# A change to a kernel

A Trainium2 kernel in raw Bass. Each change is traced through the code before it is run; then its result is given, and at the end why.

## The inputs

From the reference program:

~~~python
kernel_name = 'mk_perceiver_d1_seqx_r2_f82b91'
~~~

The reference program's inputs, by name, type and shape:

~~~text
x: float32 [16, 64, 512]
ctx_1024: float32 [16, 1601, 512]
mask_1x1xSxS2_if1: int32 [1, 1, 64, 1601]
L0_xattn_w_q: float32 [512, 512]
L0_xattn_b_q: float32 [512]
L0_xattn_w_k: float32 [512, 512]
L0_xattn_b_k: float32 [512]
L0_xattn_w_v: float32 [512, 512]
L0_xattn_b_v: float32 [512]
L0_xattn_w_o: float32 [512, 512]
L0_xattn_b_o: float32 [512]
L0_attn_wq: float32 [512, 512]
L0_attn_bq: float32 [512]
L0_attn_wk: float32 [512, 512]
L0_attn_bk: float32 [512]
L0_attn_wv: float32 [512, 512]
L0_attn_bv: float32 [512]
L0_attn_wo: float32 [512, 512]
L0_attn_bo: float32 [512]
L0_attn_rot_cos: float32 [2048, 16]
L0_attn_rot_sin: float32 [2048, 16]
L0_ffn_w_gate: float32 [2048, 512]
L0_ffn_w_up: float32 [2048, 512]
L0_ffn_w_down: float32 [512, 2048]
~~~

## The kernel

This version passes the check below. Parts that the changes do not touch are left out, as marked.

~~~python
from contextlib import ExitStack
import numpy as np
import concourse.bass as bass
import concourse.mybir as mybir
P = 128
B, S, D = 16, 64, 512
H, DK = 16, 32
S2 = 1601
FF = 2048
NC = D // DK
FFN_W = FF * D // 128
KC = D // P
ROWS = B * S
RT = ROWS // P
GROUPS = [range(0, RT // 2), range(RT // 2, RT)]
G = D // P
PAIRS = H // 2
CH = -(-S2 // P)
S2P = S2 + S2 % 2
SB = 4
SW = -(-S2P // (2 * SB)) * 2
# ... lines 22 to 27 left out
TILE_COLS = [min(S2P, TILE_OFF[j] + P * TILE_CHUNKS[j]) - TILE_OFF[j] for j in range(TILES)]
# ... lines 29 to 46 left out
PARTS = (range(0, 8), range(8, CH))
BANK = 512
# ... lines 49 to 52 left out
QSCALE = float(DK) ** -0.5
# ... lines 54 to 60 left out
AX = mybir.AxisListType
def chunk_rows(c):
    return min(P, S2 - P * c)
class Ring:
    def __init__(self, banks, engines):
        self.banks, self.engines = banks, engines
    def bank(self, n):
# ... lines 68 to 70 left out
def build(nc, x, ctx, mask, xw_q, xb_q, xw_k, xb_k, xw_v, xb_v, xw_o, xb_o,
          aw_q, ab_q, aw_k, ab_k, aw_v, ab_v, aw_o, ab_o, rot_c, rot_s,
          w_gate, w_up, w_down, out):
    with ExitStack() as whole:
        def sem(name):
            return whole.enter_context(nc.semaphore(name))
        PS = whole.enter_context(nc.psum_tensor("PS", [P, 8, BANK], F32))
        base = -(-nc.sbuf_base // 32) * 32
        size = (nc.sbuf_usable_end - base) // 32 * 32
        whole.enter_context(nc.sbuf_tensor("slab", [P, size], mybir.dt.uint8))
        class Area:
            def __init__(self, start, end=size):
                self.at, self.end = start, end
            def put(self, name, shape, dt=F32):
                n = int(np.prod(shape[1:])) * (2 if dt == BF16 else 4)
                t = nc.alloc_sbuf_tensor_at(name, shape, dt, offset=base + self.at)
                self.at += -(-n // 32) * 32
                assert self.at <= self.end, (name, self.at, self.end)
                return t
        fixed = Area(0)
        ident = fixed.put("ident", [P, P])
# ... lines 92 to 106 left out
        v_sb = one.put("v_sb", [P, CH, D])
# ... lines 108 to 110 left out
        row_on = one.put("row_on", [P, S])
        q_now = one.put("q_now", [P, 2, HG, S])
# ... lines 113 to 115 left out
        bk_col, bv_col, bq_col, bq_neg = (one.put(n, [P, G]) for n in ("bk_col", "bv_col", "bq_col", "bq_neg"))
        turns_at = one.at
        held = 4 * CH * P
        prob = [Area(turns_at + held * (i + 1)).put(f"prob{i}", [P, CH * P]) for i in range(4)]
        probT = [Area(turns_at + held * i).put(f"probT{i}", [P, HG, CH, S]) for i in range(4)]
        after_turns = turns_at + 5 * held
        pre = Area(turns_at, after_turns)
        x_n = pre.put("x_n", [P, RT, D])
        w_raw = [pre.put(f"w_raw{i}", [P, KC, D]) for i in range(2)]
        rest = Area(after_turns)
        x_nT = rest.put("x_nT", [P, KC, ROWS])
        stat, mv = rest.put("stat", [P, RT, 6]), rest.put("mv", [P, RT, 2])
        rt_ = [rest.put(f"rt{i}", [P, RT]) for i in range(5)]
        two = Area(fixed.at, after_tiles)
        aw_at = two.at
        aw = {n: two.put("aw_" + n, [P, KC, D]) for n in ("xo", "v", "q", "k")}
        bias_at = two.at
        bias_rep = {n: two.put("bias_" + n, [P, D]) for n in ("xo", "v", "o")}
        bq_c, bk_c, bq_s = (two.put(n, [P, NC]) for n in ("bq_c", "bk_c", "bq_s"))
        rc, rs, qgain = (two.put(n, [P, 1]) for n in ("rc", "rs", "qgain"))
        rsq = two.put("rsq", [P, 2])
        st2, mv2 = two.put("st2", [P, RT, 6]), two.put("mv2", [P, RT, 2])
# ... lines 138 to 153 stand in the diff
        q2 = late.put("q2", [P, ROWS // 4, NC])
        k2_at = late.at
        k2 = late.put("k2", [P, ROWS // 4, NC])
        raw_at = late.at
        raw = late.put("raw", [P, FFN_W])
        tern_gate = late.put("tern_gate", [P, FFN_W], BF16)
# ... lines 160 to 167 stand in the diff
        tern_up = Area(h_sb_at, q2_at).put("tern_up", [P, FFN_W], BF16)
        tern_down = terns.put("tern_down", [P, FFN_W], BF16)
        o_sb = Area(featT_at).put("o_sb", [P, RT, D])
        oT = Area(k2_at, raw_at).put("oT", [P, KC, ROWS])
        h3 = Area(q2_at, k2_at).put("h3", [P, RT, D])
        small = Area(v2_at)
        hqT = small.put("hqT", [P, KC, ROWS], BF16)
        q_tmp = [small.put(f"q_tmp{i}", [P, D]) for i in range(2)]
        hq = [small.put(f"hq{i}", [P, D], BF16) for i in range(RT)]
        ffn = Area(raw_at, raw_at + 4 * FFN_W)
# ... lines 178 to 209 left out
        o_taken = sem("o_taken")
        FB0 = 4
        OB = 3
# ... lines 213 to 247 left out
        def pe_fill(pe, b, s, n, first=False):
# ... lines 249 to 255 left out
            bank = bank_of(s, n)
            if kind == "k":
                g = HG * (1 - s) + i
                gs = slice(g * P, (g + 1) * P)
                mm = split_products(pe, PS[:, bank, 0:TILE_COLS[j]], [
                    (wk_hi[:, k, gs], wk_lo[:, k, gs], c_hi[j][:, k, :], c_lo[j][:, k, :]) for k in range(KC)])
            else:
                m = chunk_rows(i)
                cs = slice((i - TILE_C0[j]) * P, (i - TILE_C0[j]) * P + m)
                mm = split_products(pe, PS[0:m, bank, :], [
                    (c_hi[j][:, k, cs], c_lo[j][:, k, cs], wv_hi[:, k, :], wv_lo[:, k, :]) for k in range(KC)])
            mm.then_inc(filled, 1)
        def pe_phase(pe, b, s, fills):
# ... lines 269 to 275 left out
            def scores(n):
                if n == 0:
                    pe.wait_ge(q_ready, per_batch(b, 2, s + 1))
                    pe.wait_ge(o_taken, per_batch(b, 2 * HG, HG * s + 1))
# ... lines 280 to 286 left out
                for i in range(4):
                    for h in range(HG):
                        rows = slice(DK * i, DK * i + DK)
                        mm = pe.matmul(PS[S * h:S * h + S, i, 0:SW], q_now[rows, s, h, :],
                                       kT[rows, HG * s + h, n * SW:(n + 1) * SW], start=True, stop=True)
                mm.then_inc(qk_done, 1)
            def turn(i):
# ... lines 294 to 299 left out
                for part in range(2):
                    for c in PARTS[part]:
                        for h in range(HG):
                            rows = slice(S * h, S * h + S)
                            at = (c - PARTS[part][0]) * S
                            mm = pe.transpose(PS[:, 2 * part + h, at:at + S], prob[i][rows, c * P:(c + 1) * P],
# ... lines 306 to 308 left out
            def weigh(h):
# ... lines 310 to 318 left out
                for c in range(CH):
                    m = chunk_rows(c)
                    for i in range(4):
                        mm = pe.matmul(PS[DK * i:DK * i + DK, OB, S * h:S * h + S],
# ... lines 323 to 351 left out
        def empty_fill(eng_name, eng, b, s, n, first=False):
# ... lines 353 to 357 left out
            if kind == "k":
# ... lines 359 to 362 left out
                if eng_name == "act":
                    ins = eng.activation(dst, src, ACT.Identity, bias=bk_col[:, g:g + 1])
                else:
                    ins = eng.tensor_scalar(dst, src, bk_col[:, g:g + 1], None, ALU.add)
            else:
# ... lines 368 to 370 left out
                ins = copy(eng_name, eng, v_sb[0:m, i, :], src[0:m, :])
# ... lines 372 to 429 left out
        def copy_q(dve, b, s):
            dve.tensor_tensor(q_now[:, s, :, :], featT[:, HG * s:HG * s + HG, bass.ds(b * S, S)],
                              row_on[:, :].unsqueeze(1).to_broadcast([P, HG, S]), ALU.mult).then_inc(q_ready, 1)
        def dve_phase(dve, b, s, fills, tiles, more):
# ... lines 434 to 448 left out
            def normalise(i):
                dve.wait_ge(exp_done, per_batch(b, 8, 4 * s + i + 1))
                dve.reciprocal(rinv[:, i:i + 1], rsum[:, i:i + 1]).then_inc(rinv_ready, 1)
                dve.wait_ge(rinv_ready, per_batch(b, 8, 4 * s + i + 1))
                dve.tensor_scalar(prob[i][:, 0:S2W], prob[i][:, 0:S2W], rinv[:, i:i + 1], None, ALU.mult).then_inc(prob_ready, 1)
            def take_outputs_of():
                dve.wait_ge(pv_done, per_batch(b, 2 * HG, HG * (s + 1) + 1))
                for h in range(HG):
                    g = HG * s + h
                    dve.tensor_scalar(featT[:, g, bass.ds(b * S, S)], PS[:, OB, S * h:S * h + S],
                                      bv_col[:, g:g + 1], None, ALU.add).then_inc(o_taken, 1)
# ... lines 460 to 494 left out
        def load_tile(sp, b, j):
# ... lines 496 to 498 left out
            sp.dma_start(c_raw[j][:, :, :], src).then_inc(c_loaded[j], 16)
        def empty_pre(name, eng, f):
# ... lines 501 to 505 left out
            if f[0] == "x":
                t = f[1]
                ins = copy(name, eng, x_nT[:, :, t * P:(t + 1) * P], src.rearrange("p (k c) -> p k c", k=KC))
            else:
                _, g, h = f
                dst = featT[:, g, h * BANK:(h + 1) * BANK]
                if name == "act":
                    eng.wait_ge(bias_ready, 1)
                    ins = eng.activation(dst, src, ACT.Identity, scale=-QSCALE, bias=bq_neg[:, g:g + 1])
                else:
                    ins = eng.tensor_scalar(dst, src, bq_col[:, g:g + 1], -QSCALE, ALU.add, ALU.mult)
            ins.then_inc(pre_emptied[name], 1)
        LN_STEPS = 7
        def layernorm_stats(dve, tiles, ready, src, stat, mv, r, step, sqrt_sem):
# ... lines 520 to 527 left out
            for t in tiles:
                ins = dve.bn_aggr(mv[:, t, :], stat[:, t, :])
            ins.then_inc(step, 1)
            dve.wait_ge(step, n + 1)
            dve.tensor_scalar(r[0][:, ts], mv[:, ts, 1], EPS, None, ALU.add).then_inc(step, 1)
            dve.wait_ge(sqrt_sem, group + 1)
            dve.reciprocal(r[2][:, ts], r[1][:, ts]).then_inc(step, 1)
            dve.wait_ge(step, n + 3)
            dve.tensor_tensor(r[3][:, ts], r[0][:, ts], r[2][:, ts], ALU.mult).then_inc(step, 1)
            dve.wait_ge(step, n + 4)
            dve.tensor_tensor(r[2][:, ts], r[1][:, ts], r[3][:, ts], ALU.add).then_inc(step, 1)
            dve.wait_ge(step, n + 5)
            dve.tensor_scalar(r[3][:, ts], r[2][:, ts], 0.5, None, ALU.mult).then_inc(step, 1)
            dve.wait_ge(step, n + 6)
            dve.reciprocal(r[4][:, ts], r[3][:, ts]).then_inc(step, 1)
            dve.wait_ge(step, n + 7)
        def layernorm_sqrt(act, tiles, r, step, sqrt_sem):
            before, group = tiles[0], tiles[0] // len(tiles)
            ts = slice(before, before + len(tiles))
# ... lines 547 to 549 left out
        xo_added = sem("xo_added")
        o_added = sem("o_added")
        filled2, filled3 = sem("filled2"), sem("filled3")
        emptied2 = {"act": sem("emptied2_act"), "dve": sem("emptied2_dve")}
        emptied3 = {"act": sem("emptied3_act"), "dve": sem("emptied3_dve")}
        ln2_step, ln2_sqrt, h_ready = sem("ln2_step"), sem("ln2_sqrt"), sem("h_ready")
# ... lines 556 to 566 stand in the diff
            sem(n) for n in ("wpart_ready", "wsum_ready", "wtot_ready", "wmean_step"))
        w_scaled, w_clamped, tern_ready = sem("w_scaled"), sem("w_clamped"), sem("tern_ready")
        ident_b_ready = sem("ident_b_ready")
        quant_step, rounded, quantised = (sem(n) for n in ("quant_step", "rounded", "quantised"))
        gquant_step, grounded, gquantised = (sem(n) for n in ("gquant_step", "grounded", "gquantised"))
        stored = sem("stored")
        SMALL_LOADS = [(bias_rep["xo"], xb_o), (bias_rep["v"], ab_v), (bias_rep["o"], ab_o), (bq_c, ab_q),
                       (bk_c, ab_k), (rc, rot_c), (rs, rot_s)]
# ... lines 575 to 581 stand in the diff
            + [("k", t, "dve") for t in range(NC // 2)]
        ring2 = Ring([0, 1, 2, 3], [f[2] for f in FILLS2])
        FILLS3 = [("o", t, "act") for t in range(RT)] + [("z", t, "dve") for t in range(RT)] \
            + [("x", t, "act") for t in GROUPS[0]]
        for t in range(RT + 1):
            parts = [[(w, (t, n), e) for w, e in (("gate", "act"), ("up", "dve"))] if t < RT else []
# ... lines 588 to 592 left out
            if t >= 1:
                FILLS3.append(("down", t - 1, "dve"))
            if t == 3:
                FILLS3 += [("x", i, "act") for i in GROUPS[1]]
        ring3 = Ring([4, 5, 6, 7, 0, 1, 2, 3], [f[2] for f in FILLS3])
        at2 = {f[:2]: n for n, f in enumerate(FILLS2)}
# ... lines 599 to 604 stand in the diff
                    prev = n - len(r.banks)
                    pe.wait_ge(em[r.engines[prev]], r.emptied(prev))
            def chunks4(psum, lhs, rhs):
                for k in range(KC):
                    mm = pe.matmul(psum, lhs(k), rhs(k), start=(k == 0), stop=(k == KC - 1))
                return mm
            pe.wait_ge(o_taken, B * G + 1)
            for n, (kind, t, _) in enumerate(FILLS2):
                ring_wait(ring2, emptied2, n)
                bank = PS[:, ring2.bank(n), :]
                rows = slice(t * P, (t + 1) * P)
                if kind == "y":
                    if t == 0:
                        pe.wait_ge(aw_loaded["xo"], 16)
                    mm = chunks4(bank, lambda k: featT[:, k, rows], lambda k: aw["xo"][:, k, :])
                elif kind == "h":
                    pe.wait_ge(h_ready, t + 1)
                    for k in range(KC):
                        mm = pe.transpose(bank[:, k * P:(k + 1) * P], h_sb[:, t, k * P:(k + 1) * P], ident[:, :])
                elif kind == "v":
                    if t == 0:
                        pe.wait_ge(aw_loaded["v"], 16)
                    if t in (GROUPS[0][0], GROUPS[1][0]):
                        pe.wait_ge(emptied2["act"], ring2.emptied(at2[("h", t + len(GROUPS[0]) - 1)]))
                    mm = chunks4(bank, lambda k: featT[:, k, rows], lambda k: aw["v"][:, k, :])
                else:
                    if t == 0:
                        pe.wait_ge(aw_loaded[kind], 16)
                    for half in range(2):
                        c = 2 * t + half
                        for k in range(KC):
                            for j in range(4):
                                mm = pe.matmul(bank[32 * j:32 * j + 32, half * 256:half * 256 + 256],
                                               aw[kind][:, k, DK * c:DK * c + DK],
                                               featT[:, k, j * 256:(j + 1) * 256],
                                               start=(k == 0), stop=(k == KC - 1))
# ... lines 641 to 684 stand in the diff
                    pe.wait_ge(shifted2, STEPS)
                    pe.wait_ge(pT2_ready, STEPS)
# ... lines 687 to 693 stand in the diff
                    if t == 0:
                        pe.wait_ge(aw_loaded["o"], 16)
                        pe.wait_ge(emptied3["act"], RT)
                    mm = chunks4(bank, lambda k: oT[:, k, t * P:(t + 1) * P], lambda k: aw_out[:, k, :])
                elif kind == "x":
                    if t == 0:
                        pe.wait_ge(ident_b_ready, 1)
                    pe.wait_ge(quantised, t + 1)
                    for k in range(KC):
                        mm = pe.transpose(bank.bitcast(BF16)[:, k * P:(k + 1) * P], hq[t][:, k * P:(k + 1) * P],
                                          ident_b[:, :])
                elif kind in ("gate", "up"):
# ... lines 706 to 711 left out
                    mm = chunks4(bank, lambda k: hqT[:, k, t * P:(t + 1) * P],
                                 lambda k: w[:, k * FF + i * BANK:k * FF + (i + 1) * BANK])
                elif kind == "g":
                    t, i = t
                    pe.wait_ge(gquantised, t + 1)
                    for c in range(8):
                        mm = pe.transpose(bank.bitcast(BF16)[:, c * P:(c + 1) * P],
                                          gq[t % 2][:, (8 * i + c) * P:(8 * i + c + 1) * P], ident_b[:, :])
                else:
# ... lines 721 to 723 left out
                    for c in range(FF // P):
                        mm = pe.matmul(bank, gqT[t % 2][:, c, :], tern_down[:, c * D:(c + 1) * D],
                                       start=(c == 0), stop=(c == FF // P - 1))
                mm.then_inc(filled3, 1)
        def act_tail(act):
# ... lines 729 to 736 left out
            def round_weights(i, q):
                act.wait_ge(wmean_step, 2 * i + 2)
                act.activation(quarter_of(raw, q), quarter_of(raw, q), ACT.Copy, scale=wscale[:, i:i + 1],
                               bias=MAGIC).then_inc(w_scaled, 1)
            for n, (kind, t, e) in enumerate(FILLS2):
# ... lines 742 to 745 left out
                if (kind, t) == ("q", 0):
                    for q in range(4):
                        round_weights(0, q)
                if e != "act":
                    continue
                src = PS[:, ring2.bank(n), :]
# ... lines 752 to 754 left out
                if kind == "h":
                    ins = act.activation(featT[:, :, t * P:(t + 1) * P], src.rearrange("p (k c) -> p k c", k=KC),
                                         ACT.Copy)
                else:
                    for half in range(2):
                        c = 2 * t + half
                        ins = act.activation(q2[:, :, c], src[:, half * 256:half * 256 + 256], ACT.Identity,
                                             scale=qgain[:, 0:1], bias=bq_s[:, c:c + 1])
                ins.then_inc(emptied2["act"], 1)
            for q in range(4):
                act.wait_ge(emptied2["act"], ring2.emptied(at2[("h", RT - 1)]))
                sum_weights(1, q)
            for q in range(4):
                round_weights(1, q)
            for st in range(STEPS + 1):
                if st < STEPS:
                    act.wait_ge(shifted2, st + 1)
                    act.activation(p2[st % 2][:, :, :], p2[st % 2][:, :, :], ACT.Exp).then_inc(exp2_done, 1)
                if st >= 1:
                    t = st - 1
# ... lines 775 to 787 stand in the diff
                if e != "act":
                    continue
                src = PS[:, ring3.bank(n), :]
                act.wait_ge(filled3, n + 1)
                if kind == "o":
                    ins = act.activation(oT[:, :, t * P:(t + 1) * P], src.rearrange("p (k c) -> p k c", k=KC), ACT.Copy)
                elif kind == "x":
                    ins = act.activation(hqT[:, :, t * P:(t + 1) * P],
                                         src.bitcast(BF16)[:, 0:D].rearrange("p (k c) -> p k c", k=KC), ACT.Copy)
                elif kind == "gate":
                    t, i = t
                    if t >= 2:
                        act.wait_ge(gquantised, t - 1)
                    ins = act.activation(gated[t % 2][:, i * BANK:(i + 1) * BANK], src, ACT.Silu,
                                         scale=dq_gate[:, t:t + 1])
                else:
                    t, i = t
# ... lines 805 to 817 stand in the diff
                pool.tensor_tensor(x_res[:, t, :], x_res[:, t, :], bias_rep["o"][:, :], ALU.add).then_inc(o_added, 1)
            def total(i):
# ... lines 820 to 842 stand in the diff
                dve.wait_ge(wpart_ready, 4 * i + 4)
                dve.tensor_reduce(wsum[:, i:i + 1], wpart[:, i, :], AX.X, ALU.add).then_inc(wsum_ready, 1)
            def mean_weight(i):
                dve.wait_ge(wtot_ready, i + 1)
                dve.tensor_scalar(wmean[:, i:i + 1], wtot[:, i:i + 1], 1.0 / (FF * D), 1e-5, ALU.mult,
                                  ALU.max).then_inc(wmean_step, 1)
                dve.wait_ge(wmean_step, 2 * i + 1)
                dve.reciprocal(wscale[:, i:i + 1], wmean[:, i:i + 1]).then_inc(wmean_step, 1)
            def clamp_weights(i, q):
                part = raw[:, q * FF:(q + 1) * FF]
                dve.wait_ge(w_scaled, 4 * i + q + 1)
                dve.tensor_scalar(part, part, MAGIC + 1.0, MAGIC - 1.0, ALU.min, ALU.max).then_inc(w_clamped, 1)
            def ternary(i, q):
                part = slice(q * FF, (q + 1) * FF)
                dve.wait_ge(w_clamped, 4 * i + q + 1)
                dve.tensor_scalar(terns_of[i][:, part], raw[:, part], -MAGIC, None, ALU.add).then_inc(tern_ready, 1)
            for n, (kind, t, e) in enumerate(FILLS2):
                if e != "dve":
                    continue
                src = PS[:, ring2.bank(n), :]
                if kind == "y":
                    dve.wait_ge(xo_added, t + 1)
                    dve.wait_ge(filled2, n + 1)
                    ins = dve.tensor_tensor(x_res[:, t, :], src, x_res[:, t, :], ALU.add)
                elif kind == "v":
                    if t >= 2:
                        dve.wait_ge(v_stored[t % 2], 16 * (t // 2))
                    dve.wait_ge(filled2, n + 1)
                    ins = dve.tensor_tensor(vst[t % 2][:, :], src, bias_rep["v"][:, :], ALU.add)
                else:
                    dve.wait_ge(filled2, n + 1)
                    for half in range(2):
                        c = 2 * t + half
                        ins = dve.tensor_scalar(k2[:, :, c], src[:, half * 256:half * 256 + 256],
                                                bk_c[:, c:c + 1], None, ALU.add)
                ins.then_inc(emptied2["dve"], 1)
                if (kind, t) == ("v", GROUPS[0][-1]):
                    total_weights(0)
                    mean_weight(0)
                if (kind, t) in (("v", RT - 1), ("k", 4)):
                    for q in range(4):
                        clamp_weights(int(kind == "k"), q)
                        ternary(int(kind == "k"), q)
                if (kind, t) == ("k", 2):
                    total_weights(1)
                    mean_weight(1)
                if kind == "y" and t in (GROUPS[0][-1], GROUPS[1][-1]):
                    tiles = GROUPS[t // len(GROUPS[0])]
                    layernorm_stats(dve, tiles, lambda t: dve.wait_ge(emptied2["dve"], t + 1), x_res, st2, mv2, r2,
                                    ln2_step, ln2_sqrt)
                    for i in tiles:
# ... lines 894 to 901 stand in the diff
                    dve.tensor_scalar(qgain[:, :], rsq[:, 0:1], rsq[:, 1:2], QSCALE, ALU.add,
# ... lines 903 to 950 stand in the diff
                for i in tiles:
                    dve.tensor_scalar(h3[:, i, :], x_res[:, i, :], mv2[:, i, 0:1], r2[4][:, i:i + 1],
                                      ALU.subtract, ALU.mult).then_inc(h3_ready, 1)
            def row_scales(tiles):
                before, group = tiles[0], tiles[0] // len(tiles)
                ts, base = slice(before, before + len(tiles)), 7 * group
                dve.wait_ge(h3_ready, before + len(tiles))
                dve.tensor_reduce(am[:, ts], h3[:, ts, :], AX.X, ALU.max,
# ... lines 959 to 962 left out
                dve.reciprocal(qs[:, ts], am[:, ts]).then_inc(quant_step, 1)
                dve.tensor_scalar(dq[:, ts], am[:, ts], 1.0 / 127.0, None, ALU.mult).then_inc(quant_step, 1)
                dve.wait_ge(quant_step, base + 4)
                dve.tensor_scalar(qs[:, ts], qs[:, ts], 127.0, None, ALU.mult).then_inc(quant_step, 1)
                dve.tensor_scalar(dq_gate[:, ts], dq[:, ts], wmean[:, 0:1], None, ALU.mult).then_inc(quant_step, 1)
                dve.tensor_scalar(dq_up[:, ts], dq[:, ts], wmean[:, 1:2], None, ALU.mult).then_inc(quant_step, 1)
                dve.wait_ge(quant_step, base + 7)
            def quantise(tiles):
                for i in tiles:
                    dve.tensor_scalar(q_tmp[i % 2][:, :], h3[:, i, :], qs[:, i:i + 1], MAGIC, ALU.mult,
                                      ALU.add).then_inc(rounded, 1)
                    dve.wait_ge(rounded, i + 1)
                    dve.tensor_scalar(hq[i][:, :], q_tmp[i % 2][:, :], -MAGIC, 127.0, ALU.add,
                                      ALU.min).then_inc(quantised, 1)
            for n, (kind, t, e) in enumerate(FILLS3):
                src = PS[:, ring3.bank(n), :]
# ... lines 979 to 982 left out
                if kind == "up" and t == (0, 0):
                    normalise3(GROUPS[1])
                if e != "dve":
                    continue
                if kind == "z":
# ... lines 988 to 993 stand in the diff
                    dve.wait_ge(emptied3["act"], ring3.emptied(at3[("gate", (t, i))]))
                    dve.wait_ge(filled3, n + 1)
                    dve.scalar_tensor_tensor(out=g, in0=src, scalar=dq_up[:, t:t + 1], in1=g, op0=ALU.mult,
                                             op1=ALU.mult).then_inc(emptied3["dve"], 1)
                    if i == FF // BANK - 1:
                        row = gated[t % 2][:, :]
                        dve.wait_ge(emptied3["dve"], ring3.emptied(n))
                        dve.tensor_reduce(am2[:, t:t + 1], row, AX.X, ALU.max,
# ... lines 1002 to 1006 left out
                        dve.reciprocal(qs2[:, t:t + 1], am2[:, t:t + 1]).then_inc(gquant_step, 1)
                        dve.tensor_scalar(dq2[:, t:t + 1], am2[:, t:t + 1], wmean[:, 2:3], 1.0 / 127.0, ALU.mult,
                                          ALU.mult).then_inc(gquant_step, 1)
                        dve.wait_ge(gquant_step, 4 * t + 4)
                        dve.tensor_scalar(qs2[:, t:t + 1], qs2[:, t:t + 1], 127.0, None, ALU.mult).then_inc(grounded, 1)
                        dve.wait_ge(grounded, 2 * t + 1)
                        dve.tensor_scalar(row, row, qs2[:, t:t + 1], MAGIC, ALU.mult, ALU.add).then_inc(grounded, 1)
# ... lines 1014 to 1016 left out
                        dve.tensor_scalar(gq[t % 2][:, :], row, -MAGIC, 127.0, ALU.add,
# ... lines 1018 to 1023 left out
                else:
                    dve.wait_ge(filled3, n + 1)
                    dve.scalar_tensor_tensor(out=x_res[:, t, :], in0=src, scalar=dq2[:, t:t + 1],
                                             in1=x_res[:, t, :], op0=ALU.mult, op1=ALU.add).then_inc(emptied3["dve"], 1)
        def sync_tail(sp):
            sp.wait_ge(filled, K_READ)
            sp.dma_start(x_res[:, :, :], x.rearrange("(t p) d -> p t d", p=P)).then_inc(x_loaded, 16)
            sp.wait_ge(filled, V_READ)
            for name, src in (("xo", xw_o), ("v", aw_v), ("q", aw_q), ("k", aw_k)):
                sp.dma_start(aw[name][:, :, :], src).then_inc(aw_loaded[name], 16)
            for dst, src in SMALL_LOADS:
                sp.dma_start(dst[:, :], src).then_inc(aw_loaded["small"], 16)
            sp.wait_ge(o_taken, B * G + 1)
            sp.dma_start(raw[:, :], w_gate).then_inc(raw_loaded[0], 16)
            sp.wait_ge(filled2, at2[("y", RT - 1)] + 1)
            sp.dma_start(aw_out[:, :, :], aw_o).then_inc(aw_loaded["o"], 16)
            v_rows = v_scratch.rearrange("(t p) d -> t p d", p=P)
            for t in range(RT):
                sp.wait_ge(emptied2["dve"], ring2.emptied(at2[("v", t)]))
# ... lines 1043 to 1055 stand in the diff
            out_rows = out.rearrange("(t p) d -> t p d", p=P)
            for t in range(RT):
                sp.wait_ge(emptied3["dve"], ring3.emptied(at3[("down", t)]))
                sp.dma_start(out_rows[t], x_res[:, t, :]).then_inc(stored, 16)
            sp.wait_ge(stored, 16 * RT)
        block = whole.enter_context(nc.Block())
        @block.sync
        def _(sp):
            sp.dma_start(w_raw[0][:, :, :], xw_k).then_inc(w_loaded[0], 16)
            load_tile(sp, 0, 2)
            for dst, src in ((bk_col, xb_k), (bv_col, xb_v), (bq_col, xb_q)):
                sp.dma_start(dst[:, :], src).then_inc(small_loaded, 16)
            sp.dma_start(x_n[:, :, :], x.rearrange("(t p) d -> p t d", p=P)).then_inc(x_loaded, 16)
            load_tile(sp, 0, 0)
            load_tile(sp, 0, 1)
            sp.dma_start(w_raw[1][:, :, :], xw_v).then_inc(w_loaded[1], 16)
            sp.wait_ge(w_lo_ready, 1)
            sp.wait_ge(w_hi_ready, 1)
            sp.dma_start(w_raw[0][:, :, :], xw_q).then_inc(w_loaded[0], 16)
            load_tile(sp, 0, 3)
            for half in range(2):
                sp.dma_start(nmask[64 * half:64 * half + 64, 0:S2].bitcast(I32), mask).then_inc(mask_loaded, 16)
            for b in range(B - 1):
                for j in TILE_ORDER:
                    sp.wait_ge(filled, fill_count(b, 0, TILE_LAST[j]))
                    load_tile(sp, b + 1, j)
            sync_tail(sp)
        @block.gpsimd
        def _(pool):
            pool.memset(ident[:, :], 0.0).then_inc(ident_zero, 1)
# ... lines 1086 to 1092 left out
            for i in range(4):
                ins = pool.memset(prob[i][:, S2W:CH * P], 0.0)
            ins.then_inc(pads_ready, 1)
            pool_tail(pool)
        @block.scalar
        def _(act):
# ... lines 1099 to 1127 left out
            act.activation(row_on[:, :], PS[:, OB, 0:S], ACT.Copy).then_inc(o_taken, 1)
# ... lines 1129 to 1135 left out
        def _(dve):
            def w_low(i, dst, hi):
                dve.wait_ge(w_hi_ready, i + 1)
                dve.tensor_tensor(dst[:, :, :], w_raw[i][:, :, :], hi[:, :, :].bitcast(F32),
                                  ALU.subtract).then_inc(w_lo_ready, 1)
# ... lines 1141 to 1145 left out
            def prepare_rows():
                layernorm_stats(dve, range(RT), lambda t: dve.wait_ge(x_loaded, 16), x_n, stat, mv, rt_,
                                ln_step, ln_sqrt)
                for t in range(RT):
                    dve.tensor_scalar(x_n[:, t, :], x_n[:, t, :], mv[:, t, 0:1], rt_[4][:, t:t + 1],
                                      ALU.subtract, ALU.mult).then_inc(x_normed, 1)
            def prepare_mask():
                dve.wait_ge(mask_loaded, 32)
                dve.tensor_scalar(nmask[:, 0:S2], nmask[:, 0:S2].bitcast(I32), 0.0, MASKED, ALU.is_equal,
                                  ALU.mult).then_inc(mask_step, 1)
                dve.wait_ge(mask_step, 1)
                dve.tensor_reduce(any_key[:, :], nmask[:, 0:S2], AX.X, ALU.min).then_inc(mask_step, 1)
# ... lines 1158 to 1161 left out
                dve.tensor_scalar(any_rep[:, :], any_rep[:, :], any_key[:, 0:1], None, ALU.mult).then_inc(capped, 1)
# ... lines 1163 to 1165 left out
            dve.tensor_scalar(bq_neg[:, :], bq_col[:, :], -QSCALE, None, ALU.mult).then_inc(bias_ready, 1)
# ... lines 1167 to 1192 left out
        def _(pe):
# ... lines 1194 to 1201 left out
            def turn_rows():
                for t in range(RT):
                    bank = pre_bank(pre_at[("x", t, 0)])
                    pe.wait_ge(x_normed, t + 1)
                    for k in range(KC):
                        mm = pe.transpose(PS[:, bank, k * P:(k + 1) * P], x_n[:, t, k * P:(k + 1) * P], ident[:, :])
                    mm.then_inc(pre_filled, 1)
            def queries(g):
                for h in range(2):
                    bank = pre_bank(pre_at[("q", g, h)])
# ... lines 1212 to 1215 left out
                    for k in range(KC):
                        mm = pe.matmul(PS[:, bank, :], w_raw[0][:, k, g * P:(g + 1) * P],
# ... lines 1218 to 1244 left out
def kernel(**inputs):
# ... lines 1246 to 1254 left out
    def rows(v):
# ... lines 1256 to 1284 left out
~~~

## The check

Each version is built for the chip and then run in the instruction-level simulator with its race detector on. The run must end, and the outputs must be finite and agree with the reference within bounds. A version can fail by a data race, a semaphore race, a deadlock, NaN or inf, wrong values, a read of memory that it has not written, or a refusal by the build. The simulator fills memory that was never written with NaN and refuses most reads of bytes that still belong to an earlier tile.

## Change 1, to the kernel above

~~~diff
--- before.py
+++ after.py
@@ -138,16 +138,12 @@
         r2 = [two.put(f"r2_{i}", [P, RT]) for i in range(5)]
         wpart = two.put("wpart", [P, 3, 4])
         wsum, wtot, wmean, wscale = (two.put(n, [P, 3]) for n in ("wsum", "wtot", "wmean", "wscale"))
-        quarter = two.put("quarter", [P, 4])
         ident_b = two.put("ident_b", [P, P], BF16)
         late = Area(two.at)
         aw_out = Area(aw_at).put("aw_out", [P, KC, D])
         v2_at = late.at
-        v2 = late.put("v2", [P, 2, 4, H, 2, DK])
-        kd_at = late.at
-        kd = [late.put(f"kd{i}", [P, 2, 2, 4, S]) for i in range(2)]
-        staging = Area(kd_at, late.at)
-        vst = [staging.put(f"vst{i}", [P, D]) for i in range(2)]
+        v2 = late.put("v2", [P, B, H // 2, DK + 1])
+        vst = [late.put(f"vst{i}", [P, D]) for i in range(2)]
         h_sb_at = late.at
         h_sb = late.put("h_sb", [P, RT, D])
         q2_at = late.at
@@ -160,8 +156,7 @@
         p2 = [Area(bias_at + i * 4 * D).put(f"p2_{i}", [P, 8, S]) for i in range(2)]
         over_v = Area(aw_at + 4 * KC * D, aw_at + 4 * KC * D * 2)
         pT2 = [over_v.put(f"pT2_{i}", [P, 4, P]) for i in range(2)]
-        m2, l2 = over_v.put("m2", [P, 2, 8]), over_v.put("l2", [P, 2, 8])
-        rl2 = over_v.put("rl2", [P, 2, H, 4])
+        m2, rl2 = (over_v.put(n, [P, 2, 8]) for n in ("m2", "rl2"))
         am, qs, dq, dq_gate, dq_up, am2, qs2, dq2 = (
             over_v.put(n, [P, RT]) for n in ("am", "qs", "dq", "dq_gate", "dq_up", "am2", "qs2", "dq2"))
         terns = Area(aw_at + 4 * KC * D * 2, aw_at + 4 * KC * D * 4)
@@ -556,11 +551,10 @@
         ln3_step, ln3_sqrt, h3_ready = sem("ln3_step"), sem("ln3_sqrt"), sem("h3_ready")
         gain_step = sem("gain_step")
         v_stored = [sem(f"v_stored{i}") for i in range(2)]
-        v2_zero = sem("v2_zero")
+        v2_ones = sem("v2_ones")
         v2_loaded = sem("v2_loaded")
-        quarter_ready, kd_ready = sem("quarter_ready"), sem("kd_ready")
-        s2_done, max2_ready, shifted2, exp2_done, sum2_ready, rl2_ready = (
-            sem(n) for n in ("s2_done", "max2_ready", "shifted2", "exp2_done", "sum2_ready", "rl2_ready"))
+        s2_done, max2_ready, shifted2, exp2_done, rl2_ready = (
+            sem(n) for n in ("s2_done", "max2_ready", "shifted2", "exp2_done", "rl2_ready"))
         turned2, pT2_ready, pv2_done, o2_taken = (sem(n) for n in ("turned2", "pT2_ready", "pv2_done", "o2_taken"))
         raw_loaded = [sem(f"raw_loaded_{n}") for n in ("gate", "up", "down")]
         wpart_ready, wsum_ready, wtot_ready, wmean_step = (
@@ -575,7 +569,7 @@
         SMALLS = len(SMALL_LOADS)
         v_scratch = nc.dram_tensor("v_scratch", [ROWS, D], F32).ap()
         RAW_WEIGHTS = (w_gate, w_up, w_down)
-        SUM_STEP, TOTAL_STEP, ROUND_STEP = 4, 8, 10
+        SUM_STEP, TOTAL_STEP = 4, 10
         FILLS2 = [("y", t, "dve") for t in range(RT)] \
             + [(kind, t, e) for group in GROUPS for kind, e in (("h", "act"), ("v", "dve")) for t in group] \
             + [("q", t, "act") for t in range(NC // 2)] \
@@ -599,6 +593,11 @@
         at3 = {f[:2]: n for n, f in enumerate(FILLS3)}
         V_READ = K_READ = fill_count(B - 1, 0, NF[0] - 1)
         STEPS = 2 * PAIRS
+        OCT = H // 2
+        def place(st):
+            pair, j = divmod(st, 4)
+            u, octet = divmod(pair, 2)
+            return u, octet, j
         def pe_tail(pe):
             def ring_wait(r, em, n):
                 if n >= len(r.banks):
@@ -641,44 +640,52 @@
                 mm.then_inc(filled2, 1)
             pe.wait_ge(emptied2["act"], ring2.engines.count("act"))
             pe.wait_ge(emptied2["dve"], ring2.engines.count("dve"))
-            for st in range(STEPS + 2):
-                if st < STEPS:
-                    u, hp = divmod(st, PAIRS)
-                    pe.wait_ge(kd_ready, st + 1)
-                    if st >= 2:
-                        pe.wait_ge(shifted2, st - 1)
-                    for hh in range(2):
+            def self_scores(m):
+                if m >= 2:
+                    pe.wait_ge(shifted2, 2 * m - 2)
+                u, octet, j0 = place(2 * m)
+                for hh in range(OCT):
+                    for j in (j0, j0 + 1):
                         for i in range(2):
-                            at = ((2 * u + i) * H + 2 * hp + hh) * 4
-                            mm = pe.matmul(PS[64 * i:64 * i + 64, 4 + st % 2, hh * 256:hh * 256 + 256],
-                                           q2[:, at:at + 4, :].rearrange("p r c -> p (r c)"),
-                                           kd[st % 2][:, i, hh, :, :].rearrange("p j k -> p (j k)"),
+                            at = ((2 * u + i) * H + OCT * octet + hh) * 4
+                            mm = pe.matmul(PS[S * i:S * i + S, j, hh * S:hh * S + S],
+                                           q2[DK * j:DK * j + DK, at:at + 4, :].rearrange("p r c -> p (r c)"),
+                                           k2[DK * j:DK * j + DK, at:at + 4, :].rearrange("p r c -> p (r c)"),
                                            start=True, stop=True)
-                    mm.then_inc(s2_done, 1)
-                if 1 <= st <= STEPS:
-                    t = st - 1
-                    pe.wait_ge(exp2_done, t + 1)
-                    if t >= 2:
-                        pe.wait_ge(pT2_ready, t - 1)
-                    src = p2[t % 2][:, :, :].rearrange("p a k -> p (a k)")
-                    for q in range(4):
-                        mm = pe.transpose(PS[:, 6 + t % 2, q * P:(q + 1) * P], src[:, q * P:(q + 1) * P], ident[:, :])
-                    mm.then_inc(turned2, 1)
+                mm.then_inc(s2_done, 1)
+            def self_turn(st):
+                pe.wait_ge(exp2_done, st + 1)
                 if st >= 2:
-                    t = st - 2
-                    u, hp = divmod(t, PAIRS)
-                    pe.wait_ge(pT2_ready, t + 1)
-                    if t == 0:
-                        pe.wait_ge(v2_loaded, 64)
-                    if t % 4 == 0 and t:
-                        pe.wait_ge(o2_taken, t // 4)
-                    for hh in range(2):
-                        for jj in range(2):
-                            h = 2 * hp + hh
-                            mm = pe.matmul(PS[:, 2 * jj + h % 8 // 4, (h % 4) * P:(h % 4) * P + P],
-                                           pT2[t % 2][:, 2 * hh + jj, :],
-                                           v2[:, jj, 2 * u:2 * u + 2, h, :, :], start=True, stop=True)
-                    mm.then_inc(pv2_done, 1)
+                    pe.wait_ge(pT2_ready, st - 1)
+                src = p2[st % 2][:, :, :].rearrange("p a k -> p (a k)")
+                for q in range(4):
+                    mm = pe.transpose(PS[:, 4 + st % 2, q * P:(q + 1) * P], src[:, q * P:(q + 1) * P], ident[:, :])
+                mm.then_inc(turned2, 1)
+            def self_weigh(st):
+                u, octet, j = place(st)
+                pe.wait_ge(pT2_ready, st + 1)
+                if st == 0:
+                    pe.wait_ge(v2_loaded, 32)
+                    pe.wait_ge(v2_ones, 1)
+                else:
+                    pe.wait_ge(o2_taken, st)
+                for q in range(4):
+                    for par in range(2):
+                        for i in range(2):
+                            keys = slice(S * par, S * par + S)
+                            mm = pe.matmul(PS[S * i:S * i + S, 6 + par, q * (DK + 1):(q + 1) * (DK + 1)],
+                                           pT2[st % 2][keys, q, S * i:S * i + S],
+                                           v2[keys, 4 * j + 2 * u + i, 4 * octet + q, :], start=True, stop=True)
+                mm.then_inc(pv2_done, 1)
+            self_scores(0)
+            self_scores(1)
+            for st in range(STEPS):
+                self_turn(st)
+                if st % 2 and st // 2 + 2 < STEPS // 2:
+                    self_scores(st // 2 + 2)
+                if st >= 1:
+                    self_weigh(st - 1)
+            self_weigh(STEPS - 1)
             for n, (kind, t, _) in enumerate(FILLS3):
                 ring_wait(ring3, emptied3, n)
                 if n == 0:
@@ -687,7 +694,7 @@
                 bank = PS[:, ring3.bank(n), :]
                 if kind == "o":
                     if t == 0:
-                        pe.wait_ge(o2_taken, STEPS // 4)
+                        pe.wait_ge(o2_taken, STEPS)
                     for k in range(KC):
                         mm = pe.transpose(bank[:, k * P:(k + 1) * P], o_sb[:, t, k * P:(k + 1) * P], ident[:, :])
                 elif kind == "z":
@@ -775,13 +782,11 @@
                     act.wait_ge(turned2, t + 1)
                     if t >= 2:
                         act.wait_ge(pv2_done, t - 1)
-                    act.activation(pT2[t % 2][:, :, :].rearrange("p q c -> p (q c)"), PS[:, 6 + t % 2, :],
+                    act.activation(pT2[t % 2][:, :, :].rearrange("p q c -> p (q c)"), PS[:, 4 + t % 2, :],
                                    ACT.Copy).then_inc(pT2_ready, 1)
                 if SUM_STEP <= st < SUM_STEP + 4:
                     act.wait_ge(filled2, len(FILLS2))
                     sum_weights(2, st - SUM_STEP)
-                if ROUND_STEP <= st < ROUND_STEP + 4:
-                    round_weights(2, st - ROUND_STEP)
             for n, (kind, t, e) in enumerate(FILLS3):
                 if (kind, t) in (("x", 0), ("gate", (0, 0))):
                     layernorm_sqrt(act, GROUPS[kind == "gate"], r2, ln3_step, ln3_sqrt)
@@ -805,13 +810,16 @@
                     ins = act.activation(gqT[t % 2][:, 8 * i:8 * i + 8, :].rearrange("p c r -> p (c r)"),
                                          src.bitcast(BF16), ACT.Copy)
                 ins.then_inc(emptied3["act"], 1)
+                if (kind, t) == ("o", RT - 1):
+                    for q in range(4):
+                        round_weights(2, q)
         def pool_tail(pool):
             pool.wait_ge(aw_loaded["small"], SMALLS * 16)
             pool.wait_ge(x_loaded, 32)
             for t in range(RT):
                 pool.tensor_tensor(x_res[:, t, :], x_res[:, t, :], bias_rep["xo"][:, :], ALU.add).then_inc(xo_added, 1)
             pool.wait_ge(o_taken, B * G + 1)
-            pool.memset(v2[:, :, :, :, :, :].rearrange("p j b h q d -> p (j b h q d)"), 0.0).then_inc(v2_zero, 1)
+            pool.memset(v2[:, :, :, DK:DK + 1], 1.0).then_inc(v2_ones, 1)
             pool.tensor_copy(ident_b[:, :], ident[:, :]).then_inc(ident_b_ready, 1)
             for t in range(RT):
                 pool.wait_ge(h_ready, t + 1)
@@ -820,23 +828,8 @@
                 pool.wait_ge(wsum_ready, i + 1)
                 pool.partition_all_reduce(wtot[:, i:i + 1], wsum[:, i:i + 1], P,
                                           bass.bass_isa.ReduceOp.add).then_inc(wtot_ready, 1)
-            total(0)
-            total(1)
-            pool.wait_ge(quarter_ready, 1)
-            pool.wait_ge(emptied2["dve"], ring2.engines.count("dve"))
-            for i in range(2):
-                pool.wait_ge(v_stored[i], 16 * RT // 2)
-            k2v = k2[:, :, :].rearrange("p (b h r) c -> p b h (r c)", b=4, h=H)
-            for st in range(STEPS):
-                u, hp = divmod(st, PAIRS)
-                if st >= 2:
-                    pool.wait_ge(s2_done, st - 1)
-                for j in range(4):
-                    ins = pool.tensor_scalar(kd[st % 2][:, :, :, j, :], k2v[:, 2 * u:2 * u + 2, 2 * hp:2 * hp + 2, :],
-                                             quarter[:, j:j + 1], 0.0, ALU.mult, ALU.add)
-                ins.then_inc(kd_ready, 1)
-                if st == TOTAL_STEP:
-                    total(2)
+            for i in range(3):
+                total(i)
         def dve_tail(dve):
             terns_of = (tern_gate, tern_up, tern_down)
             def total_weights(i):
@@ -894,8 +887,6 @@
                         dve.tensor_scalar(h_sb[:, i, :], x_res[:, i, :], mv2[:, i, 0:1], r2[4][:, i:i + 1],
                                           ALU.subtract, ALU.mult).then_inc(h_ready, 1)
                 if (kind, t) == ("y", RT - 1):
-                    dve.tensor_reduce(quarter[:, :], ident[:, :].rearrange("p (j c) -> p j c", j=4), AX.X,
-                                      ALU.add).then_inc(quarter_ready, 1)
                     dve.tensor_tensor(rsq[:, 0:1], rc[:, :], rc[:, :], ALU.mult).then_inc(gain_step, 1)
                     dve.tensor_tensor(rsq[:, 1:2], rs[:, :], rs[:, :], ALU.mult).then_inc(gain_step, 1)
                     dve.wait_ge(gain_step, 2)
@@ -903,48 +894,33 @@
                                       ALU.mult).then_inc(gain_step, 1)
                     dve.wait_ge(gain_step, 3)
                     dve.tensor_scalar(bq_s[:, :], bq_c[:, :], qgain[:, 0:1], None, ALU.mult).then_inc(gain_step, 1)
-            def take_outputs(r):
-                u, half = divmod(r, 2)
-                dve.wait_ge(pv2_done, 4 * r + 4)
-                dve.wait_ge(rl2_ready, 4 * r + 4)
-                for j in range(4):
-                    for i in range(2):
-                        rows = slice(64 * i, 64 * i + 64)
-                        o = o_sb[rows, 2 * j + u, half * 256:half * 256 + 256].rearrange("p (h d) -> p h d", d=DK)
-                        src = PS[rows, j - j % 2:j - j % 2 + 2, :].rearrange(
-                            "p n (h i q d) -> p (n h) i q d", i=2, q=2, d=DK)[:, :, i, j % 2, :]
-                        w = rl2[rows, u, 8 * half:8 * half + 8, j].unsqueeze(2).to_broadcast([64, 8, DK])
-                        ins = dve.tensor_tensor(o, src, w, ALU.mult)
-                ins.then_inc(o2_taken, 1)
-            for st in range(STEPS + 1):
-                if st < STEPS:
-                    bank = PS[:, 4 + st % 2, :].rearrange("p (a k) -> p a k", k=S)
-                    dve.wait_ge(s2_done, st + 1)
-                    dve.tensor_reduce(m2[:, st % 2, :], bank, AX.X, ALU.max).then_inc(max2_ready, 1)
-                    dve.wait_ge(max2_ready, st + 1)
-                    if st >= 2:
-                        dve.wait_ge(turned2, st - 1)
-                    dve.tensor_tensor(p2[st % 2][:, :, :], bank,
-                                      m2[:, st % 2, :].unsqueeze(2).to_broadcast([P, 8, S]),
-                                      ALU.subtract).then_inc(shifted2, 1)
-                if st >= 1:
-                    t = st - 1
-                    u, hp = divmod(t, PAIRS)
-                    dve.wait_ge(exp2_done, t + 1)
-                    dve.tensor_reduce(l2[:, t % 2, :], p2[t % 2][:, :, :], AX.X, ALU.add).then_inc(sum2_ready, 1)
-                    dve.wait_ge(sum2_ready, t + 1)
-                    dve.reciprocal(rl2[:, u, 2 * hp:2 * hp + 2, :].rearrange("p h j -> p (h j)"),
-                                   l2[:, t % 2, :]).then_inc(rl2_ready, 1)
-                if st >= 5 and st < STEPS and (st - 5) % 4 == 0:
-                    take_outputs((st - 5) // 4)
+            def take_output2(st):
+                u, octet, j = place(st)
+                dve.wait_ge(pv2_done, st + 1)
+                sums = PS[:, 6:8, 0:4 * (DK + 1)].rearrange("p a (q d) -> p a q d", d=DK + 1)
+                rl = rl2[:, st % 2, :].rearrange("p (a q) -> p a q", a=2)
+                dve.reciprocal(rl, sums[:, :, :, DK]).then_inc(rl2_ready, 1)
+                dve.wait_ge(rl2_ready, st + 1)
+                o = o_sb[:, 2 * j + u, OCT * DK * octet:OCT * DK * (octet + 1)].rearrange(
+                    "p (q a d) -> p a q d", a=2, d=DK)
+                dve.tensor_tensor(o, sums[:, :, :, 0:DK], rl.unsqueeze(3).to_broadcast([P, 2, 4, DK]),
+                                  ALU.mult).then_inc(o2_taken, 1)
+            for st in range(STEPS):
+                bank = PS[:, st % 4, :].rearrange("p (a k) -> p a k", k=S)
+                dve.wait_ge(s2_done, st // 2 + 1)
+                dve.tensor_reduce(m2[:, st % 2, :], bank, AX.X, ALU.max).then_inc(max2_ready, 1)
+                dve.wait_ge(max2_ready, st + 1)
+                if st >= 2:
+                    dve.wait_ge(turned2, st - 1)
+                dve.tensor_tensor(p2[st % 2][:, :, :], bank, m2[:, st % 2, :].unsqueeze(2).to_broadcast([P, 8, S]),
+                                  ALU.subtract).then_inc(shifted2, 1)
+                if st >= 3:
+                    take_output2(st - 3)
                 if st == TOTAL_STEP - 1:
                     total_weights(2)
-                if st == TOTAL_STEP:
-                    mean_weight(2)
-            take_outputs(STEPS // 4 - 1)
-            for q in range(4):
-                clamp_weights(2, q)
-                ternary(2, q)
+            for st in range(STEPS - 3, STEPS):
+                take_output2(st)
+            mean_weight(2)
             def normalise3(tiles):
                 layernorm_stats(dve, tiles, lambda t: dve.wait_ge(emptied3["dve"], t + 1), x_res, st2, mv2, r2,
                                 ln3_step, ln3_sqrt)
@@ -988,6 +964,9 @@
                     dve.wait_ge(o_added, t + 1)
                     dve.wait_ge(filled3, n + 1)
                     dve.tensor_tensor(x_res[:, t, :], src, x_res[:, t, :], ALU.add).then_inc(emptied3["dve"], 1)
+                    if t < 4:
+                        clamp_weights(2, t)
+                        ternary(2, t)
                 elif kind == "up":
                     t, i = t
                     g = gated[t % 2][:, i * BANK:(i + 1) * BANK]
@@ -1043,13 +1022,12 @@
                 sp.dma_start(v_rows[t], vst[t % 2][:, :]).then_inc(v_stored[t % 2], 16)
             for i in range(2):
                 sp.wait_ge(v_stored[i], 16 * RT // 2)
-            v_keys = v_scratch.rearrange("r d -> (r d)").rearrange("(jj par bh t d) -> jj par t bh d",
-                                                                   jj=2, par=2, t=S, d=DK)
-            sp.wait_ge(v2_zero, 1)
-            for jj in range(2):
-                for par in range(2):
-                    sp.dma_start(v2[64 * par:64 * par + 64, jj, :, :, par, :].rearrange("p b h d -> p (b h) d"),
-                                 v_keys[jj, par]).then_inc(v2_loaded, 16)
+            v_keys = v_scratch.rearrange("r d -> (r d)").rearrange("(b q par t d) -> par t b q d",
+                                                                   b=B, q=H // 2, par=2, d=DK)
+            sp.wait_ge(o_taken, B * G + 1)
+            for par in range(2):
+                sp.dma_start(v2[S * par:S * par + S, :, :, 0:DK].rearrange("p b q d -> p (b q) d"),
+                             v_keys[par].rearrange("t b q d -> t (b q) d")).then_inc(v2_loaded, 16)
             for i in (1, 2):
                 sp.wait_ge(tern_ready, 4 * i)
                 sp.dma_start(raw[:, :], RAW_WEIGHTS[i]).then_inc(raw_loaded[i], 16)
~~~

### Trace

1. Hunks in order.
   - Layout: `quarter` and `kd` go. `v2` becomes [P,16,8,33], `vst` follows it, and later buffers move down.
   - `over_v`: `l2` goes; `m2` and `rl2` are [P,2,8].
   - Semaphores: `v2_ones` replaces `v2_zero`; `quarter_ready`, `kd_ready` and `sum2_ready` go.
   - `ROUND_STEP` goes, and `TOTAL_STEP` is 10.
   - `place` and `OCT` are new.
   - PE: scores in banks 0-3, turns in 4-5, weighing in 6-7.
   - The "o" fill waits for `o2_taken` 16.
   - ACT: copies from bank 4+t%2; `round_weights(2)` moves behind the last "o".
   - Pool: memset of the ones column; the kd loop goes.
   - DVE: `quarter` goes, `take_output2` is new, clamping of the third weight moves into the "z" fills.
   - SP: two `v2` loads replace four.

2. Layout. `v2` is 16·8·33·4 = 16896 bytes and the two `vst` are 4096, so `h_sb` starts 20992 bytes past `v2_at`; before it was 32768+8192 = 40960. Everything in `late` moves to lower addresses inside the range `late` and the old tail of `two` already covered. Could `small = Area(v2_at)`, which has no end, now reach `tern_up` at `h_sb_at`? `hqT` is 8192, the `q_tmp` 4096, the eight `hq` 8192: 20480, below 20992. The `hq` tail lies on `vst`; its DMA reads finish before `v2_loaded`, which precedes every output and hence `h3`. `tern_up` needs 16384 and `h_sb` gives 16384; `h3` and `oT` fit the 16384 of `q2` and `k2`.

3. Do the moved buffers get written while phase one still reads those bytes? `v2`'s memset, its load and `raw`'s load follow `wait_ge(o_taken, B * G + 1)`. `vst`, `h_sb`, `q2` and `k2` are written only from FILLS2 results, and PE starts those after the same wait. That places the new addresses behind phase one.

4. `v2` contents. `v_keys` uses (b q par t d) with 16·8·2·t·32 = 524288, so t = 64 and head = 2q+par. On the destination, (b q) merges because the b step is 8·33. On the source, the b step 32768 is 8·4096. The load covers columns 0:32 and the memset column 32, so the two writers name disjoint bytes. PE waits for `v2_loaded` 32, the full count of both DMAs, and `v2_ones` 1. The 33 columns are all written before the first read.

5. Scores. `place(0)` = (0,0,0), `place(6)` = (0,1,2), `place(15)` = (1,1,3). `at` peaks at (3·16+15)·4 = 252, ending at 256, the extent of `q2`. The q fill puts rows j·256.. on partitions 32j.., so rows DK*j hold batches 4j..4j+3, and (r c) gives 64 tokens. The score block is batch 4j+2u+i, head 8·octet+hh, columns up to 512. Row tile j always writes bank j, so neighbouring row tiles never share a bank, the collision the Trainium skill's PSUM page warns about.

6. Score banks reused too soon? `self_scores(2)` writes banks 0,1 and waits for `shifted2` 2, the steps 0 and 1. `self_scores(7)` waits for 12, covering steps 10 and 11 on banks 2,3. DVE at step st reads bank st%4 after `s2_done` st//2+1. Meanwhile PE writes the other pair. The first scores follow the waits on all of `emptied2`, which also show `q2` and `k2` written.

7. Turn and weigh. Column group q of `p2` holds heads 2q and 2q+1, so after transposition partition 64·par+k is the key and column 64·i+t the query. `v2[keys, 4*j+2*u+i, 4*octet+q]` matches head 8·octet+2q+par. The two 64-row tiles write bank 6 and bank 7 respectively. Column 32 accumulates the row sum. `start=True` on each matmul means nothing depends on cleared bits.

8. Is the single pair 6/7 protected? `self_weigh(st)` waits for `o2_taken` st, incremented by the last PSUM reader of st-1; DVE waits for `pv2_done` st+1. Bank 4+st%2 waits for `pT2_ready` st-1; `pT2` waits for `pv2_done` t-1; `p2` waits for `turned2` st-1.

9. `take_output2`. `sums` is [P,2,4,33]; `reciprocal` gives [P,2,4], waited on through `rl2_ready`. The `tensor_tensor` has one PSUM input and one broadcast SBUF input. `o` is (q a d) read as a q d, head 8·octet+2q+a, row tile 2j+u, partition 64i+t: batch 4j+2u+i. `o_sb` lies at `featT_at`, whose PE reads ended before the scores.

10. Reuse of `m2[st%2]`: at st=2 the reduce overwrites what shift 0 read, while `s2_done` 2 carries no `shifted2` wait. Between them DVE waits for `max2_ready` 2, from a reduce queued behind shift 0, on an engine the skill calls strict FIFO. `rl2` is covered through `pv2_done` and `o2_taken`.

11. Deadlock? At DVE st=3, `take_output2(0)` needs weigh 0, which follows turn 1 (exp 1) and `self_scores(2)` (`shifted2` 2); all precede. At PE trip 8, weigh 7 needs output 6, done at DVE st=9 after shift 9, which needs scores m=4, issued after turn 5. At st=9 `total_weights(2)` needs `wpart_ready` 12, from ACT steps 4-7; those wait for the third raw load, behind `tern_ready` 8 from the k4 fill. The last outputs 13-15 follow the loop; weigh 15 needs `o2_taken` 15, output 14. No cycle appears.

12. The moved third weight. `mean_weight(2)` gives `wmean_step` 6, which `round_weights(2)` waits for after "o" 7; "o" needs `o2_taken` 16, earlier on DVE. z t=0 then waits for `w_scaled` 9, and ACT owes nothing to z first. Can `gated`, in `raw`, be written before `ternary(2,3)` reads? The call of `normalise3(GROUPS[0])` is left out, but its statistics need z 0-3 emptied. `quantised` therefore comes later in the DVE queue than `ternary(2,3)`, and gate fills need it.

13. Handover and removed waits. "o" 0 goes to bank 4 after `shifted2` 16, `pT2_ready` 16 and `o2_taken` 16, so all eight banks are free. Pool's removed waits guarded `kd` over `vst`, which no longer exists. `total(0..2)` follow `wsum_ready` alone, and `p2` covers only the xo and v biases, already consumed.

14. Forecast: no fault met. The riskiest new access is the weighing into banks 6/7 without a second copy, closed by `pe.wait_ge(o2_taken, st)`. The remaining doubt is the byte-disjoint memset and load of `v2`. The version should pass.

Verdict before the run: it passes the check (chance of passing: 83 in 100).

### Result

The version passed the check. It also gave the right result on a Trainium2 chip.

## Why change 1 passed

A near version failed with a data race:

~~~text
PsumBankConflict: PSUM bank conflict (core 0): PE WRITE(PS) and the earlier Activation READ(PS) both use PSUM bank 7, partitions 0-31, and nothing orders them: the earlier instruction is Activation instruction #875 and engine PE is only synchronized with Activation instructions through #873.
Prior Instruction I-2465 : ACT Activation wait:S[turned2]>=2 out=[dt.float32@pT2_1_141_set:[[512, 128], [1, 512]]] in=[dt.float32@PS_set+3584:[[4096, 128], [1, 512]], 0, 1, 0] func=ActivationFunctionType.Copy  update:S[pT2_ready]++1
[cut]
~~~

From that version to this one:

~~~diff
--- before.py
+++ after.py
@@ -783,5 +783,5 @@
                     if t >= 2:
                         act.wait_ge(pv2_done, t - 1)
-                    act.activation(pT2[t % 2][:, :, :].rearrange("p q c -> p (q c)"), PS[:, 6 + t % 2, :],
+                    act.activation(pT2[t % 2][:, :, :].rearrange("p q c -> p (q c)"), PS[:, 4 + t % 2, :],
                                    ACT.Copy).then_inc(pT2_ready, 1)
                 if SUM_STEP <= st < SUM_STEP + 4:
~~~

The place where it could most easily have broken is the ACT copy of the turned probabilities. Transposes moved to `PS[:, 4 + st % 2, ...]`, and the weighing took `PS[S * i:S * i + S, 6 + par, ...]`. The copy now reads `PS[:, 4 + t % 2, :]`, so it touches only the turn banks. PE next writes such a bank in the turn two steps on, behind `pe.wait_ge(pT2_ready, st - 1)`, which counts that very copy; afterwards `pe.wait_ge(pT2_ready, STEPS)` covers the first "o" fill.

The near version still read `PS[:, 6 + t % 2, :]`. Its message names the ACT copy waiting `turned2` >= 2, that is t = 1, at `PS_set+3584` = 7·512, bank 7. PE is ordered only through #873, likely the copy of t = 0: `self_weigh(0)` waits `pT2_ready` 1 and then writes both banks 6 and 7. The PE write is likely that weighing; the message does not print it. Nothing orders it against #875.

The deciding rule comes from the message: one bank and quadrant, two engines, no order. The PSUM page agrees and calls such a collision a hardware error. That copy also reads banks the turns no longer fill.

The trace in hindsight. The forecast was right. Step 8 decided it: "Bank 4+st%2 waits for `pT2_ready` st-1" protects the moved copy, though the step never says that the copy had to leave banks 6/7, and step 14 named another risk, the DVE reads guarded by `o2_taken`.

Step 13 is false in "Pool's removed waits guarded `kd` over `vst`": only the `v_stored` waits are for that. `quarter_ready` guarded reading `quarter`, `emptied2["dve"]` the `k2` reads, and `s2_done` the reuse of `kd`. The conclusion stands, since that Pool loop is gone.

Step 11 ("wait for the third raw load") and step 12 (`gated` in `raw`, the call of `normalise3(GROUPS[0])`) rest on left-out lines. The pass shows no deadlock and no reported conflict there.

To carry over. When a change moves a PSUM stage to other banks, check that every reader's bank index moved with its writer, and that the wait before each bank's next write counts that reader.
